# A change to a kernel

A Trainium2 kernel in raw Bass for eight cores. Each change is traced through the code before it is run; then its result is given, and at the end why.

## The inputs

From the reference program:

~~~python
kernel_name = 'mk_macaron_d1_jaxref_1024_1448ea'
def setup_inputs(seed: int = 0):
    np.random.seed(seed)
    _w = jnp.asarray
    def _L0_attn_setup():
        import jax, jax.numpy as jnp
        import numpy as np
        DIM = 1024
        DIM_HEAD = 128
        HEADS = 8
        DIM_INNER = DIM_HEAD * HEADS
        key = jax.random.key(seed)
        k_x, k_qkv, k_out = jax.random.split(key, 3)
        x = jax.random.normal(k_x, (2, 2048, DIM), dtype=jnp.float32)
        gamma = jnp.ones((DIM,), dtype=jnp.float32)
        w_qkv = jax.random.uniform(k_qkv, (DIM_INNER * 3, DIM), dtype=jnp.float32, minval=-1.0, maxval=1.0) / np.sqrt(DIM)
        w_out = jax.random.uniform(k_out, (DIM, DIM_INNER), dtype=jnp.float32, minval=-1.0, maxval=1.0) / np.sqrt(DIM_INNER)
        return {'x': x, 'gamma': gamma, 'w_qkv': w_qkv, 'w_out': w_out}
    _L0_attn_in = _L0_attn_setup()
    def _L0_ffn_setup():
        import jax, jax.numpy as jnp
        import numpy as np
        LORA_DIM = 16
        LORA_TOKEN_INDEX = 1
        B, S, D, H = (4, 2048, 1024, 4096)
        key = jax.random.key(seed)
        ks = jax.random.split(key, 6)
        x = jax.random.normal(ks[0], (B, S, D), dtype=jnp.float32)
        W1 = jax.random.normal(ks[1], (H, D), dtype=jnp.float32) * 0.02
        b1 = jnp.zeros((H,), dtype=jnp.float32)
        W2 = jax.random.normal(ks[2], (D, H), dtype=jnp.float32) * 0.02
        b2 = jnp.zeros((D,), dtype=jnp.float32)
        scale = jnp.asarray(0.001, dtype=jnp.float32)
        return {'x': x, 'W1': W1, 'b1': b1, 'W2': W2, 'b2': b2, 'scale': scale}
    _L0_ffn_in = _L0_ffn_setup()
    _d = {
        "L0_attn_x": _L0_attn_in["x"],
        "L0_attn_gamma": _L0_attn_in["gamma"],
        "L0_attn_w_qkv": _L0_attn_in["w_qkv"],
        "L0_attn_w_out": _L0_attn_in["w_out"],
        "L0_ffn_W1": _L0_ffn_in["W1"],
        "L0_ffn_b1": _L0_ffn_in["b1"],
        "L0_ffn_W2": _L0_ffn_in["W2"],
        "L0_ffn_b2": _L0_ffn_in["b2"],
        "L0_ffn_scale": _L0_ffn_in["scale"],
    }
    _x0 = _d["L0_attn_x"]
    _d["L0_attn_x"] = jax.random.normal(jax.random.fold_in(jax.random.key(seed), 1), (16, 2048, 1024), dtype=_x0.dtype)
    del _x0
    return _d
~~~

## The kernel

This version passes the check below. Parts that the changes do not touch are left out, as marked.

~~~python
import contextlib
import numpy as np
import ml_dtypes
import concourse.bass as bass
import concourse.mybir as mybir
F32 = mybir.dt.float32
BF16 = mybir.dt.bfloat16
AF = mybir.ActivationFunctionType
ALU = mybir.AluOpType
AX = mybir.AxisListType
bfnp = ml_dtypes.bfloat16
DM = 1024
S = 2048
BPC = 2
H = 4096
CC = 8
HC = 32
DH = 128
HEADS = 8
NHALF = 2
HPH = 4
SCALE_ATTN = DH ** -0.5
CUSH = 30.0
NT = 1024
LN_EPS = 1e-5
QO0, K0, V0 = 0, 5 * S, 8 * S
NSLAB = 24
SLABW = 4096
SM_B1, SM_GAM, SM_B2, SM_SCALE, SM_W = 0, HC, HC + CC, HC + 2 * CC, HC + 2 * CC + 1
def host_constants():
    c = {}
    c["ident_bf"] = np.eye(128, dtype=bfnp)
    j = np.arange(128)[None, :]
    k = np.arange(128)[:, None]
    c["tri_bf"] = np.where(j >= k, 1.0, 0.0).astype(bfnp)
    mask = np.zeros((128, 4), np.float32)
    for i in range(4):
        mask[32 * i, i] = 1.0
    c["mask_f32"] = mask
    return c
class Sig:
    def __init__(self, sem, step, known):
        self.sem, self.step, self.known = sem, step, known
        self.seen, self.n = {}, 0
    def up(self, key):
        self.n += self.step
        self.seen[key] = self.n
        return self.step
    def at(self, key):
        return self.known[key] if self.known is not None else 1
COMPUTE_SIGS = (
    "sum_mm", "sq_mm", "tr_mm", "even_mm", "h_mm", "w2_mm", "proj_mm", "nrm_mm", "s_mm", "rs_mm", "pv_mm", "op_mm",
# ... lines 53 to 56 left out
DMA_SIGS = ("ini", "late", "xp0", "xp1", "xp2", "xp3", "xr0", "xr1", "xr2", "xr3", "evw", "evq", "ev0", "ev1", "xs2", "fl0", "fl1", "wc0", "wc1", "wc2", "last") + tuple(
    f"xl{i}" for i in range(8)) + tuple(f"st{i}" for i in range(8))
def fresh(st, seq, ti):
    return ti == 0 and not (st == "f1" and seq > 0)
def quads(st, seq, ti):
    if fresh(st, seq, ti):
        return [(0, 0), (1, 0), (0, 1), (1, 1)] + [(q, nh) for q in range(2, 8) for nh in range(2)]
    return [(q, nh) for q in range(8) for nh in range(2)]
def chunk_steps(st, seq, ti, q, nh):
    if fresh(st, seq, ti) and q == 0 and (st == "f1" or nh == 1):
        return [(0, 1), (1, 2), (2, 3), (3, 4), (4, 5), (5, 6), (6, 8)]
    if fresh(st, seq, ti) and q == 1 and nh == 0:
        return [(0, 4), (4, 8)]
    return [(0, 8)]
def cold(st, seq, n0):
    return st == "f1" and seq == 0 and n0 < NT
def applied_by_pool(st, seq, n0, cc):
    return cold(st, seq, n0) and 4 <= cc < 7
def next_norms(st, seq, ti):
    if ti == 0:
        return (st, seq, NT), (st, seq, NT + 512)
    if st == "f1":
        return ("at", seq, 0), ("at", seq, 512)
    if seq + 1 < BPC:
        return ("f1", seq + 1, 0), ("f1", seq + 1, 512)
    return None
# ... lines 83 to 96 left out
USES = weight_uses()
USE_NO = {name: n for n, (name, _) in enumerate(USES)}
FEED = [n for n, (name, _) in enumerate(USES) if name[0] != "at"]
AHEAD = 3
UNITS = [(h, qb) for h in range(HEADS) for qb in range(4)]
def even_on_pe(n):
    kind, st, seq, ti, j = USES[n][0]
    return kind == "w1" and fresh(st, seq, ti) and j < 2
def even_bank(n):
    kind, st, seq, ti, j = USES[n][0]
    return ((5, 4) if st == "f1" else (4, 6))[j]
FIRST = [("v", 0, t) for t in range(8)]
FIRST += [(kind, h, nb) for kind in "qk" for h in range(2) for nb in range(2)]
FIRST += [("q", 0, 2), ("k", 0, 2), ("q", 1, 2), ("k", 1, 2)] + [("v", 0, t) for t in range(8, 12)]
FIRST += [("q", 0, 3), ("k", 0, 3)] + [("v", 0, t) for t in range(12, 16)]
LATER = [("q", 1, 3), ("k", 1, 3)]
LATER += [(kind, h, nb) for kind, h in (("q", 2), ("k", 2), ("q", 3), ("k", 3), ("q", 4), ("k", 4)) for nb in range(4)]
LATER += [("v", 1, t) for t in range(16)]
PART0 = [("p0", qb, oc) for qb in (2, 3) for oc in range(CC)]
for _h in range(5, HEADS):
    LATER += [(kind, _h, nb) for kind in "qk" for nb in range(4)]
    LATER += [PART0.pop(0) for _ in range((4, 4, 2)[_h - 5])]
LATER += PART0
HALVES = [(6, 6, 6, 6)] + [(6, 4, 5, 5)] * 5 + [(6, 5, 5, 2), (3, 3, 8, 8)]
TAIL = [(qb, oc) for oc in range(CC) for qb in (1, 2)] + [(3, oc) for oc in range(CC)]
def tail_on_pool(qb, oc):
    return qb == 2 or (qb == 3 and oc % 2 == 1)
def added(qb):
    return qb >= 2
class Order:
    def __init__(self):
        self.items, self.now, self.due, self.open, self.norm_at = [], 0.0, [], False, 0.0
    def settle(self):
        later, held = [], False
        for t, item in sorted(self.due, key=lambda d: d[0]):
            if t <= self.now and not (self.open and item[0] in ("norm", "bound")) and not (held and item[0] == "sq"):
                self.items.append(item)
            else:
                held = held or item[0] == "norm"
                later.append((t, item))
        self.due = later
    def hurry(self, ui):
        self.items += [item for t, item in sorted(self.due, key=lambda d: d[0])
                       if item[0] == "tail" and item[3] == ui]
        self.due = [d for d in self.due if not (d[1][0] == "tail" and d[1][3] == ui)]
    def add(self, item, time):
        self.items.append(item)
        self.now += time
        self.settle()
    def after(self, time, item):
        self.due.append((self.now + time, item))
    def half(self, kind, h, nb, half):
        self.open = half == 0
        if kind == "p0":
            self.open = False
            self.add(("p0", kind, h, nb, 1), 1.0)
            return
        self.add(("op" if kind == "op" else "proj", kind, h, nb, half), 1.0)
        if half == 1 and kind in "qk":
            t = max(1.5, self.norm_at + 0.1 - self.now)
            if h >= 2:
                self.after(t, ("sq", kind, h, nb))
            elif nb == 3:
                for i in range(4):
                    self.after(t, ("sq", kind, h, i))
            if nb == 3:
                self.after(t + 1.7, ("norm", kind, h))
                self.norm_at = self.now + t + 1.7
                if kind == "k":
                    for lag, what in ((4.5, "bound"), (6, "root"), (7.5, "shift")):
                        self.after(t + lag, (what, h))
def attn_order():
    o = Order()
    for group in FIRST:
        for half in range(2):
            o.half(*group, half)
    later = [group + (half,) for group in LATER for half in range(1 if group[0] == "p0" else 2)]
    later += [("op", 0, oc, half) for oc in range(CC) for half in range(2)]
    scored, g = [], 0
    for ui, (h, qb) in enumerate(UNITS):
        nkt = qb * 4 + 4
        todo = [(ui, kt) for kt in range(len([1 for u, _, _ in scored if u == ui]), nkt)]
        if ui + 1 < len(UNITS):
            todo += [(ui + 1, kt) for kt in range(AHEAD)]
        put = 0
        for kt in range(nkt):
            while todo and len(scored) <= AHEAD:
                u, k = todo.pop(0)
                o.add(("s",) + UNITS[u] + (k, g, u), 0.2)
                scored.append((u, k, g))
                g += 1
            u, k, gi = scored.pop(0)
            assert (u, k) == (ui, kt)
            o.add(("pv", h, qb, kt, gi, ui), 0.25)
            if kt == 1:
                o.hurry(ui - 1)
            if added(qb) and kt == 4 * qb + 1:
                o.items.append(("split", h, qb, ui))
            if kt % 4 == 3 and (kt >= 4 * qb or not added(qb)):
                o.add(("sum", h, qb, kt // 4, gi, ui), 0.25)
            while put < (HALVES[h][qb] * (kt + 1) + nkt - 1) // nkt:
                o.half(*later.pop(0))
                put += 1
        o.items.append(("tail", h, qb, ui))
        o.after(2.0, ("out", h, qb, ui))
    assert not later and not scored
    o.now += 100
    o.settle()
    return o.items
SCHED = attn_order()
S_BANK = (0, 1, 2)
SUM_OF = {i[4]: (i[5], i[3] // 4) for i in SCHED if i[0] == "pv"}
ADD_OF = {i[4]: i[4] + (i[3] == 0) for i in SCHED if i[0] == "pv" and added(i[2]) and i[3] < 4 * i[2]}
LAST_ADD = {i[5]: i[4] for i in SCHED if i[0] == "pv" and added(i[2]) and i[3] == 4 * i[2] - 1}
LAST_G = {i[5]: i[4] for i in SCHED if i[0] == "pv"}
LAST_OF = {}
for _item in SCHED:
    if _item[0] == "proj":
        LAST_OF[("qkv".index(_item[1]), _item[2] // (1 if _item[1] == "v" else 4))] = _item
LAST_PROJ = [i[1:4] for i in SCHED if i[0] == "proj"][-1]
def emit(tables):
    nc = bass.Bass("TRN2", target_bir_lowering=False)
    C = host_constants()
    xT = nc.dram_tensor("xT", [BPC, CC, 128, S], F32, kind="ExternalInput").ap()
    outT = nc.dram_tensor("outT", [BPC, CC, 128, S], F32, kind="ExternalOutput").ap()
    wall = nc.dram_tensor("wall", [NSLAB, 128, SLABW], F32, kind="ExternalInput").ap()
    smallh = nc.dram_tensor("smallh", [128, SM_W], F32, kind="ExternalInput").ap()
    evd = nc.dram_tensor("evd", [2, 2, 16, DM], BF16, kind="Internal").ap()
    consts = {k: nc.inline_tensor(v, name=k).ap() for k, v in C.items()}
    with contextlib.ExitStack() as ctx:
        def sb(name, shape, dtype):
            return ctx.enter_context(nc.sbuf_tensor(name, shape, dtype))
        R = sb("R", [128, CC * S], F32)
# ... lines 230 to 254 left out
        nrx = sb("nrx", [128, 4], F32)
        negm = sb("negm", [128, HEADS], F32)
        b1c = small[:, SM_B1:SM_B1 + HC]
        gamc = small[:, SM_GAM:SM_GAM + CC]
        scol = small[:, SM_SCALE:SM_SCALE + 1]
        F = [xn[:, 8192 + 4096 * i: 12288 + 4096 * i].bitcast(F32) for i in range(2)]
# ... lines 261 to 264 left out
        ps = [ctx.enter_context(nc.psum_tensor(f"ps{i}", [128, 512], F32)) for i in range(8)]
        p7b = ps[7][:, :].bitcast(BF16)
        g = {}
        for name in COMPUTE_SIGS:
            g[name] = Sig(ctx.enter_context(nc.semaphore(name=name)), 1, tables.get(name))
        for name in DMA_SIGS:
            g[name] = Sig(ctx.enter_context(nc.semaphore(name=name)), 16, tables.get(name))
        def rsl(cc, t0, w=512):
            return R[:, cc * S + t0: cc * S + t0 + w]
        def xsl(st, cc, n0, w=512):
            slot = (n0 // 512) if st == "at" else (n0 // 512) % 2
            c0 = slot * 4096 + cc * 512 + n0 % 512
            return xn[:, c0:c0 + w]
        def h_act(hc, nh):
            return arena[:, hc * NT + nh * 512: hc * NT + (nh + 1) * 512]
        def r_ready(e, st, seq, n0, cc):
            if st == "f1" and seq == 0:
                name = (f"xp{cc // 2}", f"xr{cc // 2}", "xs2", "xs2")[n0 // 512]
                e.wait_ge(g[name].sem, g[name].at((cc // 2, cc // 2, 7, 7)[n0 // 512]))
            elif st == "f1":
                for c in range(CC):
                    e.wait_ge(g[f"xl{c}"].sem, g[f"xl{c}"].at((seq, n0 // NT)))
            elif st == "at":
                e.wait_ge(g["res"].sem, g["res"].at((seq, "f1", cc, n0)))
            else:
# ... lines 290 to 296 left out
        def evicted(e, seq, kind, h, nb):
            name = evicter(kind, h)
            e.wait_ge(g[name].sem, g[name].at((seq, kind, h, nb)))
        def evicter(kind, h):
            return "proj_evd" if h >= (1 if kind == "v" else 2) else "proj_ev"
        def qcol(h, nb):
            return (QO0 + h * S if h < 5 else V0 + (h - 5) * S) + nb * 512
        def kcol(h, t0):
            return K0 + (h % 3) * S + t0
        def vcol(hh, kt):
            return V0 + hh * 4 * S + kt * 512
        def ln_places(st, n0):
            if n0 % NT == 0:
                return rstd if (st, n0) == ("f2", 0) else tB, tA, rstd, 6, 7
            return tC, tC, tC, 5, 4 if (st, n0) == ("at", 1536) else 7
        def four_squares(st, seq, n0):
            return n0 < NT and st != "at" and fresh(st, seq, 0)
        def sq_place(st, seq, n0, cc):
            if four_squares(st, seq, n0):
                return xn[:, 4096 + (cc % 4) * 512: 4608 + (cc % 4) * 512]
            return sqt[:, (cc % 2) * 512:(cc % 2 + 1) * 512]
        def pooled(st, seq, n0):
            return not (n0 < NT and st != "at" and fresh(st, seq, 0))
        def split_mean(st, seq, n0):
            return pooled(st, seq, n0) and not (st == "at" and n0 >= NT)
        def square_sum(st, n0):
            return evt[3] if (st, n0) == ("at", 1536) else evt[2]
        def pool_sum(st, seq, n0):
            return (st == "f2" and n0 < NT) or (cold(st, seq, n0) and n0 > 0)
        def even_place(n):
            return ps[even_bank(n)][:, :] if even_on_pe(n) else ev[n % 2]
        def lt_place(st, seq):
            return xn[0:16, 6144:7168] if fresh(st, seq, 0) else sqt[0:16, :]
        def odd_at(st, seq):
            return oddc[(2 * seq + (st == "f2")) % 2]
        def released(n):
# ... lines 333 to 340 left out
            if m == 3:
                return "op_mm", (seq, 3, CC - 1)
            half = [i[1:4] for i in SCHED if i[0] == "proj" and i[1] == "qkv"[m]
                    and i[2] // (1 if m == 2 else 4) == hh]
            return "proj_mm", (seq,) + half[-1]
        def attn_slab(e, name):
            n = USE_NO[name]
            e.wait_ge(g[f"wc{n % 3}"].sem, g[f"wc{n % 3}"].at(n))
            return wb[n % 3]
        def tensor_program(pe):
            freed = {}
            def bank_free(b):
                if b in freed:
                    name, key = freed[b]
                    pe.wait_ge(g[name].sem, g[name].at(key))
# ... lines 356 to 374 left out
            def ln_square(st, seq, n0, cc):
                k = (st, seq, n0)
                b = ln_places(st, n0)[4]
                if cc == 0:
                    bank_free(b)
                pe.wait_ge(g["sq"].sem, g["sq"].at((k, cc)))
                pe.matmul(ps[b][:, :], meanb[:, :], sq_place(st, seq, n0, cc), start=(cc == 0), stop=(cc == CC - 1)).then_inc(g["sq_mm"].sem, g["sq_mm"].up((k, cc)))
                freed[b] = ("var", k)
            def ln_four(st, seq, n0, half):
                k = (st, seq, n0)
                b = ln_places(st, n0)[4]
                if half == 0:
                    bank_free(b)
                pe.wait_ge(g["sqa"].sem, g["sqa"].at((k, 4 * half + 3)))
                pe.matmul(ps[b][:, :], meanb[:, :], sqt[:, 512:1024], start=(half == 0), stop=(half == 1)).then_inc(
                    g["sq_mm"].sem, g["sq_mm"].up((k, 4 * half + 3)))
                freed[b] = ("var", k)
            def turn_tokens(st, seq):
                pe.wait_ge(g["tok"].sem, g["tok"].at((st, seq)))
                bank_free(7)
                for cc in range(CC):
                    i = pe.transpose(p7b[0:16, cc * 128:(cc + 1) * 128], tk[:, cc * 16:(cc + 1) * 16], ident[:, :])
                i.then_inc(g["tr_mm"].sem, g["tr_mm"].up((st, seq)))
                freed[7] = ("lq_ev", (st, seq))
            def even_row(n):
                _, st, seq, ti, j = USES[n][0]
                pe.wait_ge(g["lt_ev"].sem, g["lt_ev"].at((st, seq)))
                bank_free(even_bank(n))
                pe.matmul(ps[even_bank(n)][:, :], ident[0:16, 0:1].broadcast_to([16, 128]),
                          lt_place(st, seq)[:, j * 512:(j + 1) * 512], start=True, stop=True).then_inc(g["even_mm"].sem, g["even_mm"].up(n))
                freed[even_bank(n)] = ("wbt", (n, 1))
# ... lines 406 to 426 left out
            def ffn(st, seq):
                f = (st, seq)
                for ti in range(2):
                    t0 = ti * NT
                    base = USE_NO[("w1", st, seq, ti, 0)]
                    for n, (q, nh) in enumerate(quads(st, seq, ti)):
# ... lines 433 to 438 left out
                        for c0, c1 in steps:
                            for i in range(4):
                                if c0 == 0:
                                    bank_free(i)
                                for cc in range(c0, c1):
                                    if i == 0 and cc % 4 == 0:
                                        pe.wait_ge(g["wbt"].sem, g["wbt"].at((use, cc // 4)))
                                    if i == 0 and len(steps) > 1:
                                        done = g["xnp" if applied_by_pool(st, seq, n0, cc) else "xnd"]
                                        pe.wait_ge(done.sem, done.at((st, seq, n0, cc)))
# ... lines 449 to 475 left out
            def start():
                for cc in range(CC):
                    ln_square("f1", 0, 0, cc)
                ln_mean("f1", 0, 0)
                pe.wait_ge(g["ini"].sem, g["ini"].at("all"))
                turn_tokens("f1", 0)
                even_row(0)
                even_row(1)
            def attn(seq):
                wo = {}
                def out_projection(qb, oc, b, f0, f1, first, last):
                    if oc == 0:
                        pe.wait_ge(g["oaev"].sem, g["oaev"].at((seq, (12 if f1 == HPH else 28) + qb)))
                    for f8 in range(f0, f1):
                        hh, fc = f8 // HPH, f8 % HPH
                        if hh not in wo:
                            wo[hh] = attn_slab(pe, ("at", seq, hh, 3))
                        o0 = qcol(f8, qb)
                        m = pe.matmul(ps[b][:, :], wo[hh][:, fc * 1024 + oc * 128: fc * 1024 + (oc + 1) * 128],
                                      arena[:, o0:o0 + 512], start=(first and f8 == f0), stop=(last and f8 == f1 - 1))
                    if last and f1 == HPH:
                        m.then_inc(g["op_mm"].sem, g["op_mm"].up((seq, "p0", qb, oc)))
                        freed[b] = ("resa", (seq, "p0", qb, oc))
                    elif last:
                        m.then_inc(g["op_mm"].sem, g["op_mm"].up((seq, qb, oc)))
                        freed[b] = ("ope" if tail_on_pool(qb, oc) else "resa", (seq, qb, oc))
                pe.wait_ge(g["late"].sem, g["late"].at("all"))
                turn, scoring, groups = 0, False, 0
                for item in SCHED:
                    what = item[0]
                    if what in ("proj", "op", "p0", "norm", "bound"):
                        rot = (6, 7) if scoring else (0, 1, 2)
                        b = rot[turn % len(rot)]
                    if what == "proj":
                        _, kind, h, nb, half = item
# ... lines 511 to 527 left out
                        if half == 1:
                            m.then_inc(g["proj_mm"].sem, g["proj_mm"].up((seq, kind, h, nb)))
                            freed[b] = (evicter(kind, h), (seq, kind, h, nb))
                            turn += 1
                    elif what == "op":
                        _, _, qb, oc, half = item
                        if half == 0:
                            bank_free(b)
                        out_projection(qb, oc, b, 4 * half, 4 * half + 4, half == 0, half == 1)
                        turn += half
                    elif what == "p0":
                        _, _, qb, oc, _ = item
                        bank_free(b)
                        out_projection(qb, oc, b, 0, HPH, True, True)
                        turn += 1
                    elif what == "norm":
                        _, kind, h = item
                        bank_free(b)
# ... lines 546 to 550 left out
                        turn += 1
                    elif what == "bound":
                        h = item[1]
                        bank_free(b)
# ... lines 555 to 558 left out
                        turn += 1
                    elif what == "s":
                        _, h, qb, kt, gi, ui = item
                        if not scoring:
                            scoring, turn = True, 0
                        w0 = 128 * max(0, kt - 4 * qb)
                        b = S_BANK[gi % 3]
                        bank_free(b)
                        if qb == 0 and kt == 0:
                            for kind in "qk":
                                evicted(pe, seq, kind, h, 3)
                            evicted(pe, seq, "v", h // 4, 15)
                        q0 = qcol(h, qb)
                        k0 = kcol(h, kt * 128)
                        pe.matmul(ps[b][:, w0:512], arena[:, k0:k0 + 128], arena[:, q0 + w0:q0 + 512],
                                  start=True, stop=True).then_inc(g["s_mm"].sem, g["s_mm"].up((seq, gi)))
                        freed[b] = ("exp", (seq, gi))
                    elif what == "pv":
                        _, h, qb, kt, gi, ui = item
                        w0 = 128 * max(0, kt - 4 * qb)
                        ob, p0 = 3 + ui % 2, (gi % 8) * 512
                        name = "mask" if kt >= 4 * qb else "exp"
                        pe.wait_ge(g[name].sem, g[name].at((seq, gi)))
                        if kt == 0:
                            bank_free(ob)
                        v0 = vcol(h // 4, kt) + (h % 4) * 128
                        pe.matmul(ps[ob][:, w0:512], arena[:, v0:v0 + 128], pb[:, p0 + w0:p0 + 512],
                                  start=(kt == 0), stop=(kt == 4 * qb + 3)).then_inc(
                            g["pv_mm"].sem, g["pv_mm"].up((seq, gi)))
                        freed[ob] = ("oaev", (seq, ui))
                    elif what == "sum":
                        _, h, qb, batch, gi, ui = item
                        if ui == len(UNITS) - 1:
                            for cc in range(4):
                                ln_square("f2", seq, 0, cc)
                        if batch == 0 or added(qb):
                            bank_free(5)
                        if added(qb):
                            pe.wait_ge(g["hi"].sem, g["hi"].at((seq, ui)))
                            pe.wait_ge(g["lo"].sem, g["lo"].at((seq, ui)))
                            pe.matmul(ps[5][:, :], onesb[:, :], hi, start=True, stop=False)
                            pe.matmul(ps[5][:, :], onesb[:, :], lo, start=False, stop=False)
                        for j in range(4):
                            kt = 4 * batch + j
                            w0 = 128 * max(0, kt - 4 * qb)
                            p0 = ((gi - 3 + j) % 8) * 512
                            m = pe.matmul(ps[5][:, w0:512], onesb[:, :], pb[:, p0 + w0:p0 + 512],
                                          start=(kt == 0), stop=(kt == 4 * qb + 3))
                        m.then_inc(g["rs_mm"].sem, g["rs_mm"].up((seq, ui, batch)))
                        freed[5] = ("take", (seq, ui))
                ln_mean("f2", seq, 0)
                for n, (qb, oc) in enumerate(TAIL):
                    bank_free(n % 4)
                    out_projection(qb, oc, n % 4, 0 if qb == 1 else HPH, HEADS, True, True)
                    for cc in {1: (4, 5), 2: (6, 7)}.get(n, ()):
                        ln_square("f2", seq, 0, cc)
# ... lines 615 to 630 left out
        def scalar_program(act):
            held = {}
            def free(name):
                for s, k in held.get(name, ()):
                    act.wait_ge(g[s].sem, g[s].at(k))
            def ln_square(st, seq, n0, cc):
                k = (st, seq, n0)
                r_ready(act, st, seq, n0, cc)
                slot = f"xq{cc % 4}" if four_squares(st, seq, n0) else f"sqt{cc % 2}"
                free(slot)
                act.activation(sq_place(st, seq, n0, cc), rsl(cc, n0), AF.Square).then_inc(g["sq"].sem, g["sq"].up((k, cc)))
                if not pooled(st, seq, n0) or cc % 4 == 3:
                    held[slot] = [("sq_mm", (k, cc))]
                else:
                    held[slot] = [("sqa", (k, max(cc, cc // 4 * 4 + 1)))]
            def ln_musq(st, seq, n0):
                k = (st, seq, n0)
                _, mus, _, b, _ = ln_places(st, n0)
                if mus is tA:
                    free("tA")
                act.wait_ge(g["sum_mm"].sem, g["sum_mm"].at(k))
                act.activation(mus[:, :], ps[b][:, :], AF.Square).then_inc(g["musq"].sem, g["musq"].up(k))
            def ln_rstd(st, seq, n0):
                k = (st, seq, n0)
                _, mus, dev, _, _ = ln_places(st, n0)
                if dev is rstd:
                    free("rstd")
                act.wait_ge(g["var"].sem, g["var"].at(k))
                act.activation(dev[:, :], mus[:, :], AF.Ln, bias=cols[:, 1:2] if st == "at" else cols[:, 0:1]).then_inc(
                    g["lnv"].sem, g["lnv"].up(k))
                act.wait_ge(g["lnv"].sem, g["lnv"].at(k))
                act.activation(dev[:, :], dev[:, :], AF.Exp, scale=-0.5).then_inc(g["rstd"].sem, g["rstd"].up(k))
                held["tA"] = [("xnd", (st, seq, n0, CC - 1))]
                held["rstd"] = [("xnd", (st, seq, n0, CC - 1))]
            def ln_squares(st, seq, n0, cc0=0, cc1=CC):
                for cc in range(cc0, cc1):
                    ln_square(st, seq, n0, cc)
            def tokens(st, seq):
# ... lines 669 to 680 left out
                act.dma_start(evd[par][0], lt).then_inc(g["evw"].sem, g["evw"].up((st, seq)))
                if not fresh(st, seq, 0):
                    act.wait_ge(g["evw"].sem, g["evw"].at((st, seq)))
                act.copy(sqt[0:16, :].rearrange("t (b s o) -> t b s o", b=2, s=4),
# ... lines 685 to 713 left out
            def mean_copy(st, seq, n0):
                act.copy(evt[n0 // 512][:, :], ps[ln_places(st, n0)[3]][:, :]).then_inc(
                    g["mcopy"].sem, g["mcopy"].up((st, seq, n0)))
# ... lines 717 to 762 left out
            def attn(seq):
                act.wait_ge(g["res"].sem, g["res"].at((seq, "f1", CC - 1, S - 512)))
                turn, scoring, groups = 0, False, 0
                for item in SCHED:
                    what = item[0]
                    if what == "s" and not scoring:
                        scoring, turn = True, 0
                    if what in ("norm", "bound", "p0") or (what == "op" and item[4] == 1):
                        turn += 1
                    if what == "proj" and item[4] == 1:
                        _, kind, h, nb, half = item
                        rot = (6, 7) if scoring else (0, 1, 2)
                        b = rot[turn % len(rot)]
                        turn += 1
                        if evicter(kind, h) == "proj_evd":
                            continue
                        act.wait_ge(g["proj_mm"].sem, g["proj_mm"].at((seq, kind, h, nb)))
                        if kind == "q":
                            i = act.mul(arena[:, qcol(h, nb):qcol(h, nb) + 512], ps[b][:, :], float(SCALE_ATTN))
                        elif kind == "k":
                            i = act.copy(arena[:, kcol(h, nb * 512):kcol(h, nb * 512) + 512], ps[b][:, :])
                        else:
                            i = act.copy(arena[:, vcol(h, nb):vcol(h, nb) + 512], ps[b][:, :])
                        i.then_inc(g["proj_ev"].sem, g["proj_ev"].up((seq, kind, h, nb)))
                        if groups == 2:
                            ln_musq("at", seq, 1536)
                        if groups == 5:
                            ln_rstd("at", seq, 1536)
                        groups += 1
                    elif what == "split" and item[3] == len(UNITS) - 1:
                        ln_squares("f2", seq, 0, 0, 4)
                    elif what == "tail":
                        _, h, qb, ui = item
                        rec = tA if ui % 2 == 0 else tB
                        if ui >= 2:
                            act.wait_ge(g["oaev"].sem, g["oaev"].at((seq, ui - 2)))
                        act.wait_ge(g["rs_mm"].sem, g["rs_mm"].at((seq, ui, qb)))
                        act.activation(rec[:, :], ps[5][:, :], AF.Ln).then_inc(g["take"].sem, g["take"].up((seq, ui)))
                        act.wait_ge(g["take"].sem, g["take"].at((seq, ui)))
                        act.activation(rec[:, :], rec[:, :], AF.Exp, scale=-1.0).then_inc(
                            g["recip"].sem, g["recip"].up((seq, ui)))
                    elif what == "root":
                        h = item[1]
                        act.wait_ge(g["nprod"].sem, g["nprod"].at((seq, h, 1)))
                        act.activation(nrx[:, 3:4], nrx[:, 2:3], AF.Ln, scale=float(DM * DM), bias=cols[:, 1:2]).then_inc(
                            g["nln"].sem, g["nln"].up((seq, h)))
                        act.wait_ge(g["nln"].sem, g["nln"].at((seq, h)))
                        act.activation(nrx[:, 3:4], nrx[:, 3:4], AF.Exp, scale=0.5).then_inc(
                            g["nsqrt"].sem, g["nsqrt"].up((seq, h)))
                    elif what == "s":
                        _, h, qb, kt, gi, ui = item
                        w0 = 128 * max(0, kt - 4 * qb)
# ... lines 815 to 817 left out
                        if gi >= 8:
                            if gi - 8 in ADD_OF:
                                act.wait_ge(g["rowacc"].sem, g["rowacc"].at((seq, ADD_OF[gi - 8])))
                                act.wait_ge(g["pv_mm"].sem, g["pv_mm"].at((seq, gi - 8)))
                            else:
# ... lines 823 to 833 left out
                for n, (qb, oc) in enumerate(TAIL):
                    if not tail_on_pool(qb, oc):
                        continue
                    i = copied.index((qb, oc))
# ... lines 838 to 853 left out
        def vector_program(dve):
            held = {}
            def free(name):
                for s, k in held.get(name, ()):
                    dve.wait_ge(g[s].sem, g[s].at(k))
            def ln_add(st, seq, n0, j):
                k = (st, seq, n0)
                t = ln_places(st, n0)[0]
                if j == 0 and st != "at":
                    r_ready(dve, st, seq, n0, 0)
                if j == 0 or st == "at" or cold(st, seq, n0):
                    r_ready(dve, st, seq, n0, j + 1)
                if j == 0:
# ... lines 867 to 876 left out
            def ln_sum(st, seq, n0):
                for j in range(7):
                    ln_add(st, seq, n0, j)
            def ln_var(st, seq, n0):
                k = (st, seq, n0)
                dve.wait_ge(g["musq"].sem, g["musq"].at(k))
                dve.wait_ge(g["sq_mm"].sem, g["sq_mm"].at((k, CC - 1)))
                _, mus, _, _, b = ln_places(st, n0)
                dve.tensor_sub(mus[:, :], ps[b][:, :], mus[:, :]).then_inc(g["var"].sem, g["var"].up(k))
            def ln_one(st, seq, n0, cc):
# ... lines 887 to 892 left out
                t = tB if cc % 2 == 0 else tA
                mine = [c for c in range(cc) if c % 2 == cc % 2 and not applied_by_pool(st, seq, n0, c)]
                if mine:
                    dve.wait_ge(g["xnd"].sem, g["xnd"].at((st, seq, n0, mine[-1])))
# ... lines 897 to 920 left out
            def ln_apply(st, seq, n0, c0=0):
                for cc in range(c0, CC):
                    if not applied_by_pool(st, seq, n0, cc):
                        ln_one(st, seq, n0, cc)
            def make(n, half):
# ... lines 926 to 944 left out
            def make_slab(n):
                make(n, 0)
                make(n, 1)
# ... lines 948 to 1003 left out
            def start():
                ln_sum("f1", 0, 0)
                ln_var("f1", 0, 0)
                first_tokens("f1", 0)
                ln_one("f1", 0, 0, 0)
                ln_one("f1", 0, 0, 1)
                make(0, 0)
                ln_one("f1", 0, 0, 2)
                ln_one("f1", 0, 0, 3)
                make(0, 1)
                ln_var("f1", 0, 512)
                ln_one("f1", 0, 0, 7)
            def attn(seq):
                def residual(key, qb, oc, b):
                    dve.wait_ge(g["op_mm"].sem, g["op_mm"].at(key))
                    if key == (seq, 3, oc):
                        dve.wait_ge(g["resa"].sem, g["resa"].at((seq, "p0", 3, oc)))
                    dve.tensor_add(rsl(oc, qb * 512), rsl(oc, qb * 512), ps[b][:, :]).then_inc(
                        g["resa"].sem, g["resa"].up(key))
# ... lines 1023 to 1030 left out
                for item in SCHED:
# ... lines 1032 to 1037 left out
                    if what == "proj" and item[4] == 1:
# ... lines 1039 to 1041 left out
                        if evicter(kind, h) == "proj_evd":
                            dve.wait_ge(g["proj_mm"].sem, g["proj_mm"].at((seq, kind, h, nb)))
                            if kind == "q" and h >= 5 and nb == 0:
                                dve.wait_ge(g["pv_mm"].sem, g["pv_mm"].at((seq, LAST_G[15])))
                            if kind == "k" and h >= 3 and nb == 0:
                                dve.wait_ge(g["pv_mm"].sem, g["pv_mm"].at((seq, LAST_G[4 * (h - 3) + 3])))
                            if kind == "q":
                                i = dve.tensor_scalar_mul(arena[:, qcol(h, nb):qcol(h, nb) + 512], ps[b][:, :],
# ... lines 1050 to 1091 left out
                    elif what == "shift":
                        h = item[1]
                        dve.wait_ge(g["nsqrt"].sem, g["nsqrt"].at((seq, h)))
                        if seq > 0:
                            dve.wait_ge(g["exp"].sem, g["exp"].at((seq - 1, LAST_G[31])))
                        dve.tensor_scalar(negm[:, h:h + 1], nrx[:, 3:4], -1.01, float(CUSH), ALU.mult,
                                          ALU.add).then_inc(g["nneg"].sem, g["nneg"].up((seq, h)))
                    elif what == "split":
                        _, h, qb, ui = item
                        dve.wait_ge(g["rowacc"].sem, g["rowacc"].at((seq, LAST_ADD[ui])))
                        if held.get("hi"):
                            dve.wait_ge(g["rs_mm"].sem, g["rs_mm"].at(held["hi"]))
# ... lines 1104 to 1107 left out
                    elif what == "out":
# ... lines 1109 to 1111 left out
                        dve.wait_ge(g["recip"].sem, g["recip"].at((seq, ui)))
                        dve.wait_ge(g["pv_mm"].sem, g["pv_mm"].at((seq, LAST_G[ui])))
                        dve.tensor_mul(arena[:, o0:o0 + 512], ps[3 + ui % 2][:, :], rec[:, :]).then_inc(
                            g["oaev"].sem, g["oaev"].up((seq, ui)))
# ... lines 1116 to 1137 left out
        def gpsimd_program(pool):
            held = {}
            def attn_load(n):
                sig, key = released(n - 3)
                pool.wait_ge(g[sig].sem, g[sig].at(key))
                ld = g[f"wc{n % 3}"]
                pool.dma_start(wb[n % 3][:, :], wall[USES[n][1]], max_dma_last_dim=4096).then_inc(ld.sem, ld.up(n))
            def ln_add(st, seq, n0, j):
# ... lines 1146 to 1150 left out
                if j == 0:
                    if st == "f2":
                        pool.wait_ge(g["nrm_mm"].sem, g["nrm_mm"].at((seq, "k", HEADS - 1)))
                    i = pool.tensor_add(t[:, :], rsl(0, n0), rsl(1, n0))
                else:
# ... lines 1156 to 1176 left out
            def start():
                cst = g["cst"]
                pool.memset(nrx[:, 0:4], 1.0).then_inc(cst.sem, cst.up("warm"))
                pool.memset(meanb[:, :], 1.0 / DM)
                pool.memset(meanf[:, :], 1.0 / DM)
                pool.memset(onesb[:, :], 1.0)
                pool.memset(cols[:, 0:1], LN_EPS)
                pool.memset(cols[:, 1:2], 1e-30).then_inc(cst.sem, cst.up("all"))
                for j in range(7):
                    ln_add("f1", 0, 512, j)
                ln_apply("f1", 0, 0)
                ln_apply("f1", 0, 512)
            def add_squares(k, c0, c1):
                s = square_sum(k[0], k[2])
                for cc in range(c0, c1):
# ... lines 1192 to 1196 left out
                    if cc % 4 == 1:
                        i = pool.tensor_add(s[:, :], sqt[:, 0:512], sqt[:, 512:1024])
                    elif cc % 4 == 2:
                        i = pool.tensor_add(s[:, :], s[:, :], sqt[:, 0:512])
                    else:
# ... lines 1202 to 1204 left out
            def split_sum(k):
                t = ln_places(k[0], k[2])[0]
                pool.wait_ge(g["add"].sem, g["add"].at((k, 6)))
                if held.get("split"):
                    pool.wait_ge(g["sum_mm"].sem, g["sum_mm"].at(held["split"]))
                pool.tensor_copy(shi, t[:, :]).then_inc(g["shi"].sem, g["shi"].up(k))
                pool.wait_ge(g["shi"].sem, g["shi"].at(k))
                pool.tensor_sub(slo, t[:, :], shi).then_inc(g["slo"].sem, g["slo"].up(k))
                held["split"] = k
            def f1(seq):
                first = USE_NO[("at", seq, 0, 2)]
# ... lines 1216 to 1234 left out
            def attn(seq):
                first = USE_NO[("at", seq, 0, 2)]
                slab_of = {("at", seq, hh, m): n for n, (name, _) in enumerate(USES) for hh in range(2) for m in range(4)
                           if name == ("at", seq, hh, m)}
                pool.wait_ge(g["late"].sem, g["late"].at("all"))
                for item in SCHED:
                    what = item[0]
                    if what == "proj":
                        _, kind, h, nb, half = item
                        m, hh = "qkv".index(kind), h // (1 if kind == "v" else 4)
                        n = slab_of[("at", seq, hh, m)] + 3
                        if LAST_OF[(m, hh)] == item and n < first + 8:
                            attn_load(n)
                    elif what == "s" and item[3] >= 4 * item[2]:
                        _, h, qb, kt, gi, ui = item
                        c0 = (gi % 8) * 512 + 128 * (kt - 4 * qb)
                        pool.wait_ge(g["exp"].sem, g["exp"].at((seq, gi)))
                        pool.tensor_mul(pb[:, c0:c0 + 128], pb[:, c0:c0 + 128], tri[:, :]).then_inc(
                            g["mask"].sem, g["mask"].up((seq, gi)))
                    elif what == "s" and added(item[2]) and item[3] > 0:
                        _, h, qb, kt, gi, ui = item
                        p1, p0 = (gi % 8) * 512, ((gi - 1) % 8) * 512
                        pool.wait_ge(g["exp"].sem, g["exp"].at((seq, gi)))
                        if kt == 1:
                            if held.get("rowsum"):
                                pool.wait_ge(g["lo"].sem, g["lo"].at(held["rowsum"]))
                            held["rowsum"] = (seq, ui)
                            i = pool.tensor_add(rowsum, pb[:, p0:p0 + 512], pb[:, p1:p1 + 512])
                        else:
                            pool.wait_ge(g["rowacc"].sem, g["rowacc"].at((seq, gi - 1)))
                            i = pool.tensor_add(rowsum, rowsum, pb[:, p1:p1 + 512])
                        i.then_inc(g["rowacc"].sem, g["rowacc"].up((seq, gi)))
                    elif what == "op" and item[4] == 0 and item[3] >= 2:
                        ln_add("f2", seq, 0, item[3] - 2)
                ln_add("f2", seq, 0, 6)
                for i, (qb, oc) in enumerate([t for t in TAIL if tail_on_pool(*t)]):
                    pool.wait_ge(g["ope"].sem, g["ope"].at((seq, qb, oc)))
                    pool.wait_ge(g["resa"].sem, g["resa"].at((seq, "p0", qb, oc)))
# ... lines 1273 to 1277 left out
            for seq in range(BPC):
                f1(seq)
                attn(seq)
                for ti in range(2):
# ... lines 1282 to 1285 left out
                    for oc in range(CC):
# ... lines 1287 to 1297 left out
                        for back in range(CC):
                            if seq + 1 < BPC and (back == oc - 1 or back == oc == CC - 1):
                                st, ld = g[f"st{back}"], g[f"xl{back}"]
                                pool.wait_ge(st.sem, st.at((seq, ti)))
# ... lines 1302 to 1306 left out
        def sync_program(sp):
            R3 = R[:, :].rearrange("p (cc s) -> p cc s", cc=CC)
            def x_block(blk):
                for c in range(4):
                    s = g[f"xr{c}" if blk else f"xp{c}"]
                    sp.dma_start(R3[:, 2 * c:2 * c + 2, blk * 512:(blk + 1) * 512],
                                 xT[0][2 * c:2 * c + 2, :, blk * 512:(blk + 1) * 512].rearrange(
                                     "c p s -> p c s")).then_inc(s.sem, s.up(c))
            def even_load(k, n):
# ... lines 1316 to 1320 left out
                sp.wait_ge(sig.sem, sig.at((st, seq)))
                before = [m for m in FEED[:k] if m % 2 == n % 2 and not even_on_pe(m)]
                if before:
                    sp.wait_ge(g["wbt"].sem, g["wbt"].at((before[-1], 1)))
# ... lines 1325 to 1329 left out
            for k, n in enumerate(FEED):
# ... lines 1331 to 1335 left out
                if 2 <= k < 2 + CC:
                    s = g["xs2"]
                    sp.dma_start(rsl(k - 2, NT, NT), xT[0][k - 2][:, NT:S]).then_inc(s.sem, s.up(k - 2))
                if not even_on_pe(n):
                    even_load(k, n)
                for half in range(2):
# ... lines 1342 to 1364 left out
def build():
    _, counts = emit({})
    nc, _ = emit(counts)
    return nc
def weight_slabs(w_qkv, w_out, w1, w2):
    f32 = np.float32
    out = np.empty((NSLAB, 128, SLABW), f32)
    out[0:8] = np.asarray(w1, f32).reshape(8, 512, CC, 128).transpose(0, 3, 2, 1).reshape(8, 128, SLABW)
    out[8:16] = np.asarray(w2, f32).reshape(CC, 128, 4, 8, 128).transpose(0, 4, 3, 2, 1).reshape(8, 128, SLABW)
    qkv = np.asarray(w_qkv, f32).reshape(3, 2, 512, CC, 128).transpose(1, 0, 4, 3, 2).reshape(2, 3, 128, SLABW)
    wo = np.asarray(w_out, f32).reshape(DM, 2, 4, 128).transpose(1, 3, 2, 0).reshape(2, 128, SLABW)
    for hh in range(NHALF):
        out[16 + hh * 4:19 + hh * 4] = qkv[hh]
        out[19 + hh * 4] = wo[hh]
    return out
# ... lines 1380 to 1398 left out
def gather_outputs(results):
    outs = []
    for r in results:
        o = np.asarray(r["outT"]).reshape(BPC, DM, S).transpose(0, 2, 1)
        outs.append(o)
    return np.ascontiguousarray(np.concatenate(outs, axis=0))
from concourse.bass_utils import run_bass_kernel_spmd
def kernel(**inputs):
    maps = shard_inputs(**inputs)
    nc = build()
    res = run_bass_kernel_spmd(nc, maps, core_ids=list(range(8)))
    return gather_outputs(res.results)
~~~

## The check

Each version is built for the chip and then run in the instruction-level simulator with its race detector on. The run must end, and the outputs must be finite and agree with the reference within bounds. A version can fail by a data race, a semaphore race, a deadlock, NaN or inf, wrong values, a read of memory that it has not written, or a refusal by the build. The simulator fills memory that was never written with NaN and refuses most reads of bytes that still belong to an earlier tile.

## Change 1, to the kernel above

~~~diff
--- before.py
+++ after.py
@@ -113,16 +113,13 @@
 LATER += [(kind, h, nb) for kind, h in (("q", 2), ("k", 2), ("q", 3), ("k", 3), ("q", 4), ("k", 4)) for nb in range(4)]
 LATER += [("v", 1, t) for t in range(16)]
 PART0 = [("p0", qb, oc) for qb in (2, 3) for oc in range(CC)]
-for _h in range(5, HEADS):
-    LATER += [(kind, _h, nb) for kind in "qk" for nb in range(4)]
-    LATER += [PART0.pop(0) for _ in range((4, 4, 2)[_h - 5])]
-LATER += PART0
-HALVES = [(6, 6, 6, 6)] + [(6, 4, 5, 5)] * 5 + [(6, 5, 5, 2), (3, 3, 8, 8)]
+LATER += [(kind, h, nb) for h in range(5, HEADS) for kind in "qk" for nb in range(4)] + PART0
+HALVES = [(4, 5, 7, 8)] + [(3, 3, 6, 8)] * 5 + [(3, 3, 5, 7), (3, 3, 8, 8)]
 TAIL = [(qb, oc) for oc in range(CC) for qb in (1, 2)] + [(3, oc) for oc in range(CC)]
 def tail_on_pool(qb, oc):
     return qb == 2 or (qb == 3 and oc % 2 == 1)
-def added(qb):
-    return qb >= 2
+def added(h, qb):
+    return qb == 2 or (qb == 3 and h < HEADS - 1)
 class Order:
     def __init__(self):
         self.items, self.now, self.due, self.open, self.norm_at = [], 0.0, [], False, 0.0
@@ -190,9 +187,9 @@
             o.add(("pv", h, qb, kt, gi, ui), 0.25)
             if kt == 1:
                 o.hurry(ui - 1)
-            if added(qb) and kt == 4 * qb + 1:
+            if added(h, qb) and kt == 4 * qb + 1:
                 o.items.append(("split", h, qb, ui))
-            if kt % 4 == 3 and (kt >= 4 * qb or not added(qb)):
+            if kt % 4 == 3 and (kt >= 4 * qb or not added(h, qb)):
                 o.add(("sum", h, qb, kt // 4, gi, ui), 0.25)
             while put < (HALVES[h][qb] * (kt + 1) + nkt - 1) // nkt:
                 o.half(*later.pop(0))
@@ -206,8 +203,8 @@
 SCHED = attn_order()
 S_BANK = (0, 1, 2)
 SUM_OF = {i[4]: (i[5], i[3] // 4) for i in SCHED if i[0] == "pv"}
-ADD_OF = {i[4]: i[4] + (i[3] == 0) for i in SCHED if i[0] == "pv" and added(i[2]) and i[3] < 4 * i[2]}
-LAST_ADD = {i[5]: i[4] for i in SCHED if i[0] == "pv" and added(i[2]) and i[3] == 4 * i[2] - 1}
+ADD_OF = {i[4]: i[4] + (i[3] == 0) for i in SCHED if i[0] == "pv" and added(i[1], i[2]) and i[3] < 4 * i[2]}
+LAST_ADD = {i[5]: i[4] for i in SCHED if i[0] == "pv" and added(i[1], i[2]) and i[3] == 4 * i[2] - 1}
 LAST_G = {i[5]: i[4] for i in SCHED if i[0] == "pv"}
 LAST_OF = {}
 for _item in SCHED:
@@ -588,12 +585,12 @@
                         freed[ob] = ("oaev", (seq, ui))
                     elif what == "sum":
                         _, h, qb, batch, gi, ui = item
-                        if ui == len(UNITS) - 1:
+                        if ui == len(UNITS) - 1 and batch == qb:
                             for cc in range(4):
                                 ln_square("f2", seq, 0, cc)
-                        if batch == 0 or added(qb):
+                        if batch == 0 or added(h, qb):
                             bank_free(5)
-                        if added(qb):
+                        if added(h, qb):
                             pe.wait_ge(g["hi"].sem, g["hi"].at((seq, ui)))
                             pe.wait_ge(g["lo"].sem, g["lo"].at((seq, ui)))
                             pe.matmul(ps[5][:, :], onesb[:, :], hi, start=True, stop=False)
@@ -789,7 +786,7 @@
                         if groups == 5:
                             ln_rstd("at", seq, 1536)
                         groups += 1
-                    elif what == "split" and item[3] == len(UNITS) - 1:
+                    elif what == "sum" and item[3:] == (3, LAST_G[31], 31):
                         ln_squares("f2", seq, 0, 0, 4)
                     elif what == "tail":
                         _, h, qb, ui = item
@@ -1251,7 +1248,7 @@
                         pool.wait_ge(g["exp"].sem, g["exp"].at((seq, gi)))
                         pool.tensor_mul(pb[:, c0:c0 + 128], pb[:, c0:c0 + 128], tri[:, :]).then_inc(
                             g["mask"].sem, g["mask"].up((seq, gi)))
-                    elif what == "s" and added(item[2]) and item[3] > 0:
+                    elif what == "s" and added(item[1], item[2]) and item[3] > 0:
                         _, h, qb, kt, gi, ui = item
                         p1, p0 = (gi % 8) * 512, ((gi - 1) % 8) * 512
                         pool.wait_ge(g["exp"].sem, g["exp"].at((seq, gi)))
~~~

### Trace

**Step 1. The diff, hunk by hunk.**
- `LATER`: the `p0` groups that stood between the q/k projections of heads 5 to 7 move to behind them all. `HALVES` becomes `[(4,5,7,8)] + [(3,3,6,8)]*5 + [(3,3,5,7),(3,3,8,8)]`. It sets how many halves each unit takes, and with that the turns of banks 6 and 7.
- `added(h, qb)`: false for unit 31 (head 7, qb 3), true for every other unit with qb 2 or 3.
- `attn_order`: unit 31 loses its `split` and gets `sum` items at kt 3, 7, 11 and 15.
- `ADD_OF`, `LAST_ADD`: lose unit 31.
- PE `sum`: the four `ln_square("f2")` are guarded by `batch == qb`; bank 5, `hi` and `lo` follow the new `added`.
- ScalarE: `ln_squares("f2", seq, 0, 0, 4)` moves from unit 31's `split` to its last `sum`.
- Pool: `rowsum`/`rowacc` is skipped for unit 31.

**Step 2. Totals of halves.** `LATER` in halves: q1/k1 block 3 is 4; q2..k4 is 24 groups, 48; v1 is 16 groups, 32; heads 5 to 7 are 24 groups, 48; `p0` is 16 single items; `op` is 16. The sum is 164. New `HALVES`: 24 + 5·20 + 18 + 22 = 164. Old: 24 + 5·20 + 18 + 22 = 164. So `assert not later and not scored` holds, and the build does not stop there.

**Step 3. Unit 31's row sum.** Batch 0 takes `bank_free(5)` and starts at kt 0 with `start=(kt == 0)`; batches 1 to 3 add, and kt 15 stops. The pb slots `(gi - 3 + j) % 8` are the four of the batch. `take` for unit 31 follows `rs_mm` at `(seq, 31, 3)`, which is `at((seq, ui, qb))`. Does anything still wait on a `hi`, `lo` or `rowacc` of unit 31? The printed waits sit under `added`, `split` and `ADD_OF`, and none is entered. The else branch on slot reuse in ScalarE is left out. The visible part closes.

**Step 4. The squares of f2.** `item[3:] == (3, LAST_G[31], 31)` matches the item made at kt 15, whose tuple ends `kt // 4, gi, ui`. ScalarE writes `xn[:, 4096 + ...]`, since `four_squares("f2", seq, 0)` is true. PE reads them at the same item, batch 3. PE's batches 0 to 2 do not wait on `sq`. For bank 7: is an `op` half issued behind the squares and before the tail? Unit 31 has 8 halves, and at kt 14 `(8*15 + 15)//16` is 8, so none remains at kt 15. `bank_free(7)` closes the reuse.

**Step 5. When is a head's first score issued?** In `attn_order` the loop fills `scored` while `len(scored) <= AHEAD`, up to four entries, before each pv. At pv kt the last score issued is kt+3. For a unit with 16 tiles, the next unit's kt 0 is issued at the beginning of iteration kt 13. The halves of iteration kt are placed only after its pv, so that score has the halves up to iteration 12 before it.

**Step 6. What that score needs.** On PE:
`if qb == 0 and kt == 0: for kind in "qk": evicted(pe, seq, kind, h, 3)` and `evicted(pe, seq, "v", h // 4, 15)`.
These are waits on PE itself for evictions that need `proj_mm`, which PE raises on the second half of the group. Each group must therefore stand before the score in `SCHED`.
Positions at which the groups end: head 1 q/k 4, head 2 20, head 3 36, head 4 52, v1 84, head 5 100, head 6 116, head 7 132.

**Step 7. Halves placed before each first score, new table.** With 8 halves in qb 3, iteration 12 reaches `(8*13 + 15)//16 = 119//16 = 7`.
- Head 1: 4+5+7+7 = 23, needs 4.
- Head 2: 24+12+7 = 43, needs 20.
- Head 3: 44+19 = 63, needs 36.
- Head 4: 64+19 = 83, needs 52 for q/k and 84 for v1.
- Head 5: 84+19 = 103, needs 100.
- Head 6: 104+19 = 123, needs 116.
- Head 7: 124+3+3+5+`(7*13+15)//16` = 135+6 = 141, needs 132.

Head 4 is one half short.

**Step 8. Is the missing half really behind the score?** Unit 15 is (3, 3), with 76 halves before it. Iteration 13 gives `(8*14 + 15)//16 = 127//16 = 7`; iteration 14 gives `135//16 = 8`. Half 84 is `("proj", "v", 1, 15, 1)`, placed in iteration 14. The score `("s", 4, 0, 0, g, 16)` is placed at the head of iteration 13. The old table had 5 for qb 3: 64+6+4+5 = 79, and iteration 12 gives `(5*13 + 15)//16 = 5`, so 84 halves, exactly enough. The count has no slack, and the change loses it.

**Step 9. Can another increment let the wait through?** `evicter("v", 1)` is `proj_evd`, and the value waited on is that of key `(seq, "v", 1, 15)`. `DVE` raises `proj_evd` in `SCHED` order, each after `proj_mm` of its own group. The `proj_mm` of v(1, 15) comes only with half 1, which PE issues later than the waiting score. The recorded value in `counts` is the group's own number in DVE's program, one above that of the group before. PE stands at the wait; DVE stands at `proj_mm`; the other engines run out of work behind them. `Sig.at` finds its key, so the two emit passes do not object.

**Step 10. Remaining places.** No `p0` group comes earlier than before, and all come after head 3's units 14 and 15 are finished, so their `oaev` waits are met. Projections q5 onward start at half 85, behind pv of unit 15 except for at most the last iterations' banks, and half 85 itself falls in unit 16. `weight_uses` and `released` are left out; slab loads follow `LAST_OF`, whose order among projections is unchanged.

**Step 11. Weighing.** One fault was found. In sequence 0, PE waits before unit 16's first score for the eviction of v(1, 15), whose second half it issues only in the next iteration. It does not depend on timing. The forecast is a deadlock.

Verdict before the run: it deadlocks (chance of passing: 3 in 100).

### Result

The version deadlocked.

~~~text
DeadlockException: Deadlock detected!
simulate(): machine quiescent with 5 timeline(s) still parked — deadlock:
  Core 0: DVE waits for PE, PE waits for DVE.
  Core 0: DVE is stuck at I-22649 (EventSemaphore, just before kernel.py:1050): proj_mm (Sem106) is 71 and must be >= 72. PE I-4232 (Matmult, kernel.py:519) would add 1, but comes 11 instructions after I-4221, where PE is stuck; 120 more instructions would add to it.
  Core 0: PE is stuck at I-4221 (EventSemaphore, just before kernel.py:570): proj_evd (Sem121) is 39 and must be >= 40. DVE I-22650 (TensorCopy, kernel.py:1050) would add 1, but comes 1 instruction after I-22649, where DVE is stuck; 88 more instructions would add to it.
  Core 0: PL is stuck at I-26473 (EventSemaphore, just before kernel.py:1249): exp (Sem127) is 160 and must be >= 161. ACT I-17543 (Activation, kernel.py:822) would add 1, but comes 1 instruction after I-17542, where ACT is stuck; 479 more instructions would add to it.
  Core 0: SP is stuck at I-28205 (EventSemaphore, just before kernel.py:1344): proj_mm (Sem106) is 71 and must be >= 96. PE I-4232 (Matmult, kernel.py:519) would add 1, but comes 11 instructions after I-4221, where PE is stuck; 120 more instructions would add to it.
  Core 0: ACT is stuck at I-17542 (EventSemaphore, just before kernel.py:822): s_mm (Sem108) is 160 and must be >= 161. PE I-4222 (Matmult, kernel.py:570) would add 1, but comes 1 instruction after I-4221, where PE is stuck; 479 more instructions would add to it.
~~~

## Trying a fix

Steps 6 to 8 found this fault. PE at line 570 waits for `proj_evd` 40, the eviction of v(1, 15); DVE at line 1050 waits for `proj_mm` 72, which PE's matmul at line 519 raises only 11 instructions later. A repair can place half 84 before unit 16's first score: the old row for head 3 gives 64+6+4+5+5 = 84. The same table is too late at head 4 also, for head 5's `root`.

~~~diff
--- before.py
+++ after.py
@@ -115,5 +115,5 @@
 PART0 = [("p0", qb, oc) for qb in (2, 3) for oc in range(CC)]
 LATER += [(kind, h, nb) for h in range(5, HEADS) for kind in "qk" for nb in range(4)] + PART0
-HALVES = [(4, 5, 7, 8)] + [(3, 3, 6, 8)] * 5 + [(3, 3, 5, 7), (3, 3, 8, 8)]
+HALVES = [(4, 5, 7, 8)] + [(3, 3, 6, 8)] * 2 + [(6, 4, 5, 5)] * 2 + [(3, 3, 6, 8), (3, 3, 5, 7), (3, 3, 8, 8)]
 TAIL = [(qb, oc) for oc in range(CC) for qb in (1, 2)] + [(3, oc) for oc in range(CC)]
 def tail_on_pool(qb, oc):
~~~

The total stays 24+40+40+20+18+22 = 164, and half 84 comes at iteration 12 of unit 15. Head 5's k group ends at half 100; in the failing table that is iteration 6 of unit 19, some 5.7 time units before the score, while `root` is due after 7.5. With (6, 4, 5, 5) it is iteration 0, 9.4 units before. Head 5's `bound` clears an open group by only 0.05, and left-out lines remain a risk; success is likely. Chance of passing: 84 in 100.

The patched version passed the check.

The run confirms that half 84 now precedes unit 16's first score; the patched version was not run on a chip. The patch cures the deadlock. It gives up the change's pacing for heads 3 and 4. Head 3's row alone closes the reported wait. With the change's row for head 4, `attn_order` places head 5's `root` behind head 5's first score; that this would stop the kernel rests on a guess at left-out lines 815 to 817, and no run restored head 3's row alone.

## Why change 1 failed

The rule is that a group whose eviction a score waits on must end before that score in `SCHED`, because PE issues both in that order. It comes from the waits under `if qb == 0 and kt == 0`. Before the change, head 3's row kept this order by pacing alone, with no half to spare.

A chip would hang too (not run): the Trainium skill, in "Debugging Trainium Hangs", lists an unsatisfiable set of semaphore waits as a cause of a hang.

The trace in hindsight. Steps 5 to 8 decided it: 83 halves against 84 needed. Step 9 named the two waits of the message. Recounted, the totals of 164, the end positions and the placed counts of steps 6 and 7 stand.

Step 7 counts only halves needed by evictions. It does not count the delay after which `root` is placed; the try added that count for head 5.

Step 3 left ScalarE's slot-reuse branch open because its lines are left out. The failing run stopped before unit 31 and does not test it. The patched version keeps the same `added(h, qb)` and the moved squares of step 4, and passes the check.

To carry over. When a table that paces filler work between scores is changed, count for each head the halves placed before its first score and compare with the last half that score waits on, since a matching total of 164 proves nothing about the order on PE's own queue.
